# A change to a kernel

A Trainium2 kernel in raw Bass. Each change is traced through the code before it is run; then its result is given, and at the end why.

## The kernel

This version passes the check below. Parts that the changes do not touch are left out, as marked.

~~~python
from contextlib import ExitStack
import concourse.bass as bass
from concourse import mybir
F32 = mybir.dt.float32
F32R = mybir.dt.float32r
BF16 = mybir.dt.bfloat16
U32 = mybir.dt.uint32
I32 = mybir.dt.int32
ALU = mybir.AluOpType
ACT = mybir.ActivationFunctionType
AX_X = mybir.AxisListType.X
P = 128
# ... lines 13 to 15 left out
def xattn_moe_kernel(nc, x, ctx_in, wq_t, wg_t, bg, wkv_t, wo_t, wr, we, be, out):
    B, L, D = x.shape
    S = ctx_in.shape[1]
    E = we.shape[0]
    KT = D // P
    ST = S // P
    TT = L // P
# ... lines 23 to 28 left out
    W = D + 2 * E
    GATES, TOKEN, PADDED = D, D + E, D + E + 1
    ROWS = B * L + P
    PAIRS = 2 * B * L
    M0 = (2 * (B - 1) * L - E * (P - 1) + P - 1) // P
    M_ALL = PAIRS // P + E - 1
# ... lines 35 to 44 stand in the diff
        def sem(name):
            return stack.enter_context(nc.semaphore(name))
        R = sb("R", [P, 2 * E, KT, D], F32R)
# ... lines 48 to 64 left out
        e_raw = wraw[:, 0, :, :]
# ... lines 66 to 72 left out
        be_all = wraw[:, :, :, :].rearrange("p s t d -> p (s t) d")
# ... lines 74 to 76 left out
        zeros = sb("zeros", [P, W])
        bias = sb("bias", [P, D])
        num = sb("num", [P, 2, W])
# ... lines 80 to 82 left out
        x2 = gate
# ... lines 84 to 86 left out
        xn = [r[:, 0:D] for r in rows]
        ident = sb("ident", [P, P])
        before = sb("before", [P, P], BF16)
        ones = sb("ones", [P, P], BF16)
        full = [num[:, 0, 0:P], num[:, 0, P:2 * P]]
        mask = sb("mask", [P, CW])
# ... lines 93 to 98 stand in the diff
        place_p = sb("place_p", [P, P], BF16)
        below = sb("below", [P, E, E])
        stats = sb("stats", [P, 6])
        mv = sb("mv", [P, 2, TT, 2])
        rstd = sb("rstd", [P, 2, TT])
        mhalf = sb("mhalf", [P, TT])
# ... lines 105 to 118 left out
        early_run = sb("early_run", [P, E])
# ... lines 120 to 127 left out
        run = sb("run", [P, E])
# ... lines 129 to 133 left out
        nt = sb("nt", [P, 1 + E])
        tb = sb("tb", [P, E])
        last_t = sb("last_t", [P, 1])
        tile_t = sb("tile_t", [P, M1])
        tile_e = sb("tile_e", [P, M1])
        tile_b = sb("tile_b", [P, M1])
# ... lines 140 to 148 stand in the diff
        kvb = [stack.enter_context(nc.psum_tensor(f"kvb{i}", [P, D], F32)) for i in range(2)]
        marks = gate[:, :, :].rearrange("p t d -> p (t d)").bitcast(BF16)[:, 0:2 * E * P].rearrange("p (t e c) -> p t e c", t=2, e=E)
        late_z = [a[:, :].rearrange("p (k c) -> p k c", k=KT) for a in kvb]
        kvp = kvb[0][:, 0:G * HC].rearrange("p (g c) -> p g c", g=G)
        w_loaded = [sem(f"w_loaded{i}") for i in range(2 * 4 + 3)]
        ctx_first = sem("ctx_first")
        small_loaded, x_loaded, be_loaded = sem("small_loaded"), sem("x_loaded"), sem("be_loaded")
# ... lines 156 to 173 stand in the diff
        PER = {
            "t_c": ST, "h_c": ST, "l_c": ST, "t_x": TT, "h_x": TT, "l_x": TT, "t_a": TT, "h_a": TT, "l_a": TT,
            "t_z": TT, "h_z": TT, "k": ST, "v": ST, "kv": ST, "q": G, "g": TT, "at": TT, "wo": TT,
            "logit": TT, "prefix": TT, "expk": ST, "khat": ST, "v_copied": ST, "kvbd": 1,
            "expq": G, "qhat": G, "biased": TT, "gate": TT, "mean_x": 1, "scale_x": 1, "xn": TT, "ag": TT,
            "x2": TT, "mean_x2": TT, "scale_x2": TT, "x2n": TT, "logit_copied": TT, "gap": TT, "egap": TT, "picked": TT,
            "ranked": TT, "slot": TT,
        }
        SEMS = {name: sem(name) for name in PER}
        def nth(name, b, i):
            return (b + 1) * PER[name] + i + 1
        MOE = {name: sem(name) for name in ("t_m", "h_m", "l_m", "m_done", "y_copied")}
# ... lines 186 to 204 left out
        for step, kind, i in KEYS + QUERIES:
# ... lines 206 to 213 left out
        def place(uses, name, i, second=0):
# ... lines 215 to 225 left out
        for step, kind, i in KEYS:
# ... lines 227 to 233 left out
        START = tiles(0) + [("T", "z", 0), ("T", "z", 1)] + tiles(1) + [("L", "", 0), ("T", "z", 2)] + tiles(2)
# ... lines 235 to 241 left out
        def _(sp):
            srcs = [wkv_t[:, 0:D], wkv_t[:, D:2 * D], wq_t, wg_t, wo_t]
            def load_w_chunks(n):
                for k in range(KT):
                    sp.dma_start(w_raw[n][:, k, :], srcs[n][k * P:(k + 1) * P, :]).then_inc(chunk_loaded(KT * n + k), 16)
            def load_w(n):
                sp.dma_start(w_raw[n], srcs[n].rearrange("(k p) d -> p k d", p=P)).then_inc(chunk_loaded(KT * n), 16)
            def ctx_pair(b, j):
                sp.wait_ge(SEMS["t_c"], nth("t_c", b, 2 * j - 3))
                sp.dma_start(ctx_raw[:, j % 2, :, :],
                             ctx_in[b, 2 * j * P:(2 * j + 2) * P, :].rearrange("(t p) d -> p t d", p=P)).then_inc(ctx_loaded[j % 2], 16)
            def store_x2(b):
                sp.wait_ge(SEMS["x2"], nth("x2", b, TT - 1))
                sp.dma_start(out_rows[bass.ds(b * L, L), :].rearrange("(t p) d -> p t d", p=P), x2[:, :, :]).then_inc(x2_stored, 16)
            def load_x(b):
                sp.dma_start(x_raw, x[b, :, :].rearrange("(t p) d -> p t d", p=P)).then_inc(x_loaded, 16)
            sp.dma_start(ctx_raw[:, 0, 0, :], ctx_in[0, 0:P, :]).then_inc(ctx_first, 16)
            load_w_chunks(WK)
            sp.dma_start(ctx_raw[:, 0, 1, :], ctx_in[0, P:2 * P, :]).then_inc(ctx_loaded[0], 16)
            load_w_chunks(WV)
            sp.dma_start(wr_sb[:, :, :], wr.rearrange("(k p) e -> p k e", p=P)).then_inc(small_loaded, 16)
            sp.dma_start(bias[:, :], bg.rearrange("(a d) -> a d", a=1).broadcast_to((P, D))).then_inc(small_loaded, 16)
# ... lines 264 to 266 left out
            sp.wait_ge(w_low, KT)
            load_w(WO)
            sp.wait_ge(w_low, 2 * KT)
# ... lines 270 to 272 left out
            with sp.Fori(0, B - 1) as b:
                ctx_pair(b + 1, 0)
                ctx_pair(b + 1, 1)
                store_x2(b)
                load_x(b + 1)
# ... lines 278 to 291 stand in the diff
            load_halves(2)
            sp.wait_ge(wx_stored, 16 * 2 * (E - 1))
# ... lines 294 to 301 stand in the diff
            for m in range(XS):
                load_tile(m)
            sp.wait_ge(SEMS["g"], nth("g", B - 1, TT - 1))
            load_halves(4)
            load_halves(5)
            load_tile(XS)
            store_x2(B - 1)
            sp.wait_ge(SEMS["wo"], nth("wo", B - 1, TT - 1))
# ... lines 310 to 324 stand in the diff
                load_tile(m)
        @block.gpsimd
        def _(pool):
            for name in ("scale_x", "scale_x2"):
                pool.sem_inc(SEMS[name], PER[name])
            pool.sem_inc(x2_stored, 16)
            n_step = [0, 0, 0]
            def link(ins):
                n_step[0] += 1
                ins.then_inc(pool_step, 1)
                pool.wait_ge(pool_step, n_step[2] * n_step[1] + n_step[0])
            def passed():
                pool.sem_inc(pool_passed, 1)
            link(nc.gpsimd.memset(zeros[:, :], 0.0))
            nc.gpsimd.memset(zeros[:, PADDED:PADDED + 1], 1.0).then_inc(zeroed, 1)
            link(nc.gpsimd.memset(ident[:, :], 0.0))
            link(nc.gpsimd.affine_select(out=ident[:, :], in_=ident[:, :], compare_op=ALU.not_equal, fill=1.0,
                                         base=0, pattern=[[-1, P]], channel_multiplier=1))
            link(nc.gpsimd.memset(full[1], 1.0))
            nc.gpsimd.memset(vones[:, :, :, HD:HC], 1.0).then_inc(consts, 1)
            nc.gpsimd.memset(mhalf[:, :], -0.5).then_inc(consts, 1)
            nc.gpsimd.memset(nt[:, 0:1], 0.0).then_inc(consts, 1)
            nc.gpsimd.memset(run[:, :], 0.0).then_inc(consts, 1)
            nc.gpsimd.memset(used[:, 0:1], 0.0).then_inc(consts, 1)
            nc.gpsimd.memset(pad_token[:, :], 0.0).then_inc(consts, 1)
            for t in range(TT):
                nc.gpsimd.iota(rows[t][:, TOKEN:TOKEN + 1], pattern=[[0, 1]], base=t * P - L, channel_multiplier=1,
                               allow_small_or_imprecise_dtypes=True).then_inc(consts, 1)
                nc.gpsimd.memset(rows[t][:, PADDED:W], 0.0).then_inc(consts, 1)
            link(nc.gpsimd.iota(token[:, :], pattern=[[P, 2]], base=0, channel_multiplier=1, allow_small_or_imprecise_dtypes=True))
            nc.gpsimd.tensor_copy(token_b[:, :], token[:, :]).then_inc(consts, 1)
# ... lines 356 to 361 stand in the diff
            link(nc.gpsimd.memset(mask[:, 0:P], 0.5))
            link(nc.gpsimd.memset(mask[:, P:CW], 1.0))
            m4 = mask[:, 0:P].rearrange("p (h e) -> p h e", h=HG)
            for ap, pat in ((m4, [[-HD, HG], [0, HD]]), (mask[:, P:CW], [[-HD, HG]])):
                link(nc.gpsimd.affine_select(out=ap, in_=ap, compare_op=ALU.is_ge, fill=0.0, base=0,
                                             pattern=pat, channel_multiplier=1))
                link(nc.gpsimd.affine_select(out=ap, in_=ap, compare_op=ALU.is_ge, fill=0.0, base=HD - 1,
                                             pattern=[[-s, c] for s, c in pat], channel_multiplier=-1))
            link(nc.gpsimd.memset(full[0], 0.0))
            link(nc.gpsimd.affine_select(out=full[0], in_=full[0], compare_op=ALU.is_ge, fill=1.0,
                                         base=0, pattern=[[-1, P]], channel_multiplier=1))
            link(nc.gpsimd.memset(below[:, :, :], 0.0))
            link(nc.gpsimd.affine_select(out=below[:, :, :], in_=below[:, :, :], compare_op=ALU.is_ge, fill=1.0,
                                         base=0, pattern=[[-1, E], [1, E]], channel_multiplier=0))
            nc.gpsimd.tensor_copy(before[:, :], full[0]).then_inc(consts, 1)
            nc.gpsimd.tensor_copy(ones[:, :], full[1]).then_inc(consts, 1)
            link(nc.gpsimd.iota(num[:, 0, 2 * P:3 * P], pattern=[[1, P]], base=0, channel_multiplier=0, allow_small_or_imprecise_dtypes=True))
            nc.gpsimd.tensor_copy(place_p[:, :], num[:, 0, 2 * P:3 * P]).then_inc(consts, 1)
# ... lines 380 to 385 left out
            def scale(k, t0, n, name, b, i):
# ... lines 387 to 389 left out
                nc.gpsimd.tensor_tensor(shift[:, k, t0:t0 + n], shift[:, k, t0:t0 + n], rstd[:, k, t0:t0 + n],
                                        ALU.mult).then_inc(SEMS["scale" + name], 1)
            def load_expert(e, h):
                pool.dma_start(e_raw[:, 2 * h:2 * h + 2, :],
                               we[e, h * 2 * P:(h + 1) * 2 * P, :].rearrange("(k p) f -> p k f", p=P)).then_inc(e_loaded[h], 16)
# ... lines 395 to 429 stand in the diff
            start, per = n_step[0], TT + 1
            with pool.Fori(0, B - 1) as b:
                n_step[1:] = [per, b]
# ... lines 433 to 443 left out
                scale(0, 0, TT, "_x", b + 1, 0)
                scatter(b, 2)
                scatter(b, 3)
                cut_to_dram(2 * b + 3, 1)
# ... lines 448 to 465 stand in the diff
                    pool.wait_ge(x2_stored, 16 * B)
# ... lines 467 to 479 stand in the diff
            for step, kind, i in START:
                if step == "M":
                    if i == M0 + 2:
                        pool.wait_ge(planned, 2)
                    if i >= 2:
                        add_rows(i - 2)
                elif step == "K":
                    scatter(last, i)
# ... lines 488 to 494 stand in the diff
                act.sem_inc(SEMS[name], PER[name])
            act.sem_inc(MOE["h_m"], 2)
            def high_w(u):
                act.wait_ge(chunk_loaded(u), 16)
                nc.scalar.copy(w_hi(u // KT)[:, u % KT, :], w_raw[u // KT][:, u % KT, :]).then_inc(w_high, 1)
# ... lines 500 to 508 left out
            LAST = B - 1
# ... lines 510 to 512 left out
            def norm(k, t, name, b, src):
                nc.scalar.activation(xn[t], src, ACT.Identity, bias=shift[:, k, t:t + 1], scale=rstd[:, k, t:t + 1]).then_inc(SEMS[name], 1)
            def norm_x(b, t, before_):
                act.wait_ge(SEMS["scale_x"], nth("scale_x", b, 0))
# ... lines 517 to 522 stand in the diff
                if t >= 2:
                    act.wait_ge(SEMS["t_a"], nth("t_a", b, t))
                norm(1, t, "x2n", b, x2[:, t, :])
            def keys(b, before_):
                for step, kind, i in KEYS:
                    if before_ is None and (step, i) in CHUNKS and kind in ("", "z"):
# ... lines 529 to 550 left out
            def queries(b):
                for step, kind, i in QUERIES:
# ... lines 553 to 562 left out
                        act.wait_ge(SEMS["qhat"], nth("qhat", b, i - 2)) if i >= 2 else act.wait_ge(SEMS["khat"], nth("khat", b, ST + i - 2))
                        nc.scalar.activation(expq[:, i % 2, :], pj_bank("expq", i)[:, :], ACT.Exp).then_inc(SEMS["expq"], 1)
                    elif step == "G":
# ... lines 566 to 572 stand in the diff
                    act.wait_ge(wx_stored, 16 * 2 * (E - 1))
                act.wait_ge(MOE["m_done"], mth(m - 2))
                nc.scalar.copy(xsT_hi[:, slot, :, :], tp[slot][:, :, :]).then_inc(MOE["h_m"], 1)
            act.wait_ge(zeroed, 1)
            nc.scalar.activation(egap[:, :], zeros[:, 0:1], ACT.Exp)
# ... lines 578 to 586 left out
            def scale_y(m):
                act.wait_ge(MOE["y_copied"], mth(m))
                nc.scalar.activation(y_sb[m % YS], y_sb[m % YS], ACT.Identity, scale=w_sel[:, m % (2 * YS):m % (2 * YS) + 1]).then_inc(y_scaled, 1)
            for step, kind, i in START:
                if step == "T" and kind == "m":
                    high_m(i, i % 2)
# ... lines 593 to 600 stand in the diff
                elif step == "L":
                    exp_gap(LAST, i)
            scale_y(M_ALL - 1)
        @block.vector
        def _(dve):
            for name in ("l_c", "l_x", "l_a", "khat", "kvbd", "qhat", "biased", "mean_x", "ag", "x2", "mean_x2",
                         "logit_copied", "ranked", "gap", "picked", "slot"):
                dve.sem_inc(SEMS[name], PER[name])
            for name in ("l_m", "y_copied"):
                dve.sem_inc(MOE[name], 2)
            n_step = [0, 0, 0]
            def link(ins):
                n_step[0] += 1
                ins.then_inc(dve_step, 1)
                dve.wait_ge(dve_step, n_step[2] * n_step[1] + n_step[0])
            def passed():
                dve.sem_inc(dve_passed, 1)
            def low_w(u):
                dve.wait_ge(w_high, u + 1)
                nc.vector.tensor_tensor(w_lo(u // KT)[:, u % KT, :], w_raw[u // KT][:, u % KT, :], w_hi(u // KT)[:, u % KT, :].bitcast(F32),
                                        ALU.subtract).then_inc(w_low, 1)
            LAST = B - 1
            def low(kind, b, i):
                hi, lo = halves(kind, i)
                dve.wait_ge(SEMS["h_" + kind], nth("h_" + kind, b, i))
                nc.vector.tensor_tensor(lo, tp_bank("l_" + kind, i)[:, :, :], hi.bitcast(F32), ALU.subtract).then_inc(SEMS["l_" + kind], 1)
            def low_m(m, slot):
                dve.wait_ge(MOE["h_m"], mth(m))
                nc.vector.tensor_tensor(xsT_lo[:, slot, :, :], tp[slot][:, :, :], xsT_hi[:, slot, :, :].bitcast(F32), ALU.subtract).then_inc(MOE["l_m"], 1)
# ... lines 630 to 638 left out
            def centre(k, t0, n, name):
                nc.vector.tensor_scalar(shift[:, k, t0:t0 + n], mv[:, k, t0:t0 + n, 0], -1.0, None, ALU.mult)
                nc.vector.tensor_scalar(rstd[:, k, t0:t0 + n], mv[:, k, t0:t0 + n, 1], NORM_EPS, None, ALU.add).then_inc(SEMS[name], 1)
            def pick_two(b, t, bank):
# ... lines 643 to 647 left out
                nc.vector.tensor_tensor(gap[:, :], top[:, 1:2], top[:, 0:1], ALU.subtract).then_inc(SEMS["gap"], 1)
# ... lines 649 to 652 left out
                nc.vector.tensor_tensor(members[:, t % 2, :], both[:, t % 2, 0, :], both[:, t % 2, 1, :], ALU.add).then_inc(SEMS["picked"], 1)
# ... lines 654 to 699 left out
            def attend(b, t):
# ... lines 701 to 707 left out
                dve.wait_ge(SEMS["t_a"], nth("t_a", b, t - 2)) if t >= 2 else dve.wait_ge(SEMS["t_x"], nth("t_x", b, TT - 1))
# ... lines 709 to 715 left out
                nc.vector.scalar_tensor_tensor(num[:, t % 2, 0:D], gate[:, t, :], 1.0, num[:, t % 2, 0:D], ALU.add, ALU.mult).then_inc(SEMS["ag"], 1)
            def residual(b, t):
                dve.wait_ge(SEMS["wo"], nth("wo", b, t))
                nc.vector.tensor_tensor(x2[:, t, :], pj_bank("x2", t)[:, :], x_raw[:, t, :], ALU.add).then_inc(SEMS["x2"], 1)
                dve.wait_ge(SEMS["x2"], nth("x2", b, t))
# ... lines 721 to 724 left out
            def queries(b, planning=()):
                for step, kind, i in QUERIES:
# ... lines 727 to 734 left out
                    elif step == "Q":
                        dve.wait_ge(SEMS["expq"], nth("expq", b, i))
                        nc.vector.scalar_tensor_tensor(qhat[:, i, :], expq[:, i % 2, :], 1.0, qhat[:, i, :],
                                                       ALU.min, ALU.add).then_inc(SEMS["qhat"], 1)
                        next(planning, None) if b is LAST else None
                    elif step == "G":
# ... lines 741 to 744 left out
                        nc.vector.tensor_tensor(gate[:, i, :], pj_bank("biased", i)[:, :], bias[:, :], ALU.add).then_inc(SEMS["biased"], 1)
# ... lines 746 to 750 left out
            def pay(m):
# ... lines 752 to 754 left out
                row = xs_raw[:, m % XS, :]
                nc.vector.tensor_scalar(w_sel[:, n:n + 1], row[:, bass.ds(e + GATES, 1)], 1.0, None, ALU.mult)
                nc.vector.scalar_tensor_tensor(out_idx[:, n:n + 1], pad_token[:, bass.ds(e, 1)], row[:, PADDED:PADDED + 1], row[:, TOKEN:TOKEN + 1],
                                               ALU.mult, ALU.add).then_inc(paid, 1)
            def over(ap, n):
                return ap.rearrange("p (a e) -> p a e", a=1).broadcast_to((P, n, E))
            def each(ap, n):
                return ap.rearrange("p (a e) -> p a e", e=1).broadcast_to((P, ap.shape[1], n))
            def count_tiles(tmp, k0, n, test):
                cmp_ = tmp[:, 0:E * n].rearrange("p (e t) -> p e t", e=E)
                link(nc.vector.tensor_tensor(cmp_, each(run[:, :], n), steps[:, k0:k0 + n].rearrange("p (a t) -> p a t", a=1).broadcast_to((P, E, n)), test))
                link(nc.vector.tensor_reduce(nt[:, 1:1 + E], cmp_, AX_X, ALU.add))
            def first_tiles(tmp):
# ... lines 768 to 783 stand in the diff
                first_tiles(tmp)
# ... lines 785 to 825 stand in the diff
                link(nc.vector.tensor_scalar(early_run[:, :], early_run[:, :], -1.0, float(2 * P), ALU.mult, ALU.add))
                link(nc.vector.tensor_tensor(member_place[:, :, :], early[:, :, :], over(early_run[:, :], 2), ALU.add))
                link(nc.vector.tensor_tensor(early[:, :, :], tokens, early[:, :, :], ALU.subtract))
                link(nc.vector.tensor_tensor(early[:, :, :], early[:, :, :], member_place[:, :, :], ALU.subtract))
                link(nc.vector.scalar_tensor_tensor(list_place[:, :, :], early_members[:, :, :], 0.0, early[:, :, :], ALU.is_equal, ALU.mult))
                link(nc.vector.tensor_tensor(list_place[:, :, :], list_place[:, :, :], member_place[:, :, :], ALU.add))
                dve.wait_ge(x2_stored, 16 * B + 16)
                yield
                for t in range(2):
                    for e in range(E):
                        last = nc.vector.tensor_scalar(marks[:, t, e, :], place_p[:, :], list_place[:, t, e:e + 1], None, ALU.is_equal)
                    last.then_inc(pads_marked, 1)
                    yield
            def find_pads(bank):
                dve.wait_ge(pads_found, 1)
                link(nc.vector.tensor_copy(list_place[:, 0, :], bank[:, 0:E]))
                nc.vector.tensor_tensor(pad_token[:, :], bank[:, E:2 * E], list_place[:, 0, :], ALU.add).then_inc(pads_found, 1)
# ... lines 843 to 848 left out
            dve.wait_ge(consts, N_CONSTS)
            keys(0, None)
            for b in range(B - 1):
                queries(b)
                keys(b + 1, b)
# ... lines 854 to 864 stand in the diff
                    pay(i)
                elif step == "M":
                    copy_y(i)
                    if 9 <= i < 12:
                        next(planning, None)
# ... lines 870 to 878 left out
        def _(pe):
            for name in ("t_c", "t_x", "t_a", "t_z", "k", "v", "kv", "q", "g", "at", "wo", "logit", "prefix"):
                pe.sem_inc(SEMS[name], PER[name])
            for name in ("t_m", "m_done"):
                pe.sem_inc(MOE[name], 2)
            pe.wait_ge(pool_step, 3)
            LAST = B - 1
# ... lines 886 to 897 left out
            def three(bank, s_hi, s_lo, m_hi, m_lo, chunk0=None):
                for k in range(KT):
                    if chunk0 is not None:
                        pe.wait_ge(w_low, chunk0 + k + 1)
# ... lines 902 to 922 left out
            def keys(b, before_):
                for step, kind, i in KEYS:
# ... lines 925 to 934 left out
                    elif step == "P":
# ... lines 936 to 938 left out
                        three(free(PJ_USES, pj, b, "expk" if kind == "k" else "v_copied", i),
                              lambda k: ctxT_hi[:, i % 2, k, :], lambda k: ctxT_lo[:, i % 2, k, :],
                              lambda k: w_hi(w)[:, k, :], lambda k: w_lo(w)[:, k, :],
                              KT * w if before_ is None and i == 0 else None).then_inc(SEMS[kind], 1)
# ... lines 943 to 946 left out
                    elif step == "KV":
                        if before_ is None and i == 0:
                            pe.wait_ge(consts, N_CONSTS)
# ... lines 950 to 958 left out
            def turn_m(m):
                pe.wait_ge(xs_loaded[m % XS], 16 * (m // XS) + 16)
# ... lines 961 to 964 left out
            def queries(b):
                for step, kind, i in QUERIES:
                    if step == "Q":
                        if i == 0:
                            pe.wait_ge(SEMS["l_x"], nth("l_x", b, TT - 1))
# ... lines 970 to 974 left out
                    elif step == "A":
# ... lines 976 to 983 left out
                        last.then_inc(SEMS["at"], 1)
                    elif step == "T" and kind == "c":
                        if b is LAST:
                            pe.wait_ge(SEMS["l_a"], nth("l_a", LAST, 2))
# ... lines 988 to 1000 left out
            pe.wait_ge(w_low, 5 * KT)
            for b in range(B - 1):
                queries(b)
                keys(b + 1, b)
# ... lines 1005 to 1011 stand in the diff
                    return R[:, bass.ds(block_of, 1), k, :].rearrange("p a d -> p (a d)")
                three(pj[slot], lambda k: xsT_hi[:, slot, k, :], lambda k: xsT_lo[:, slot, k, :],
                      lambda k: part(2 * e, k), lambda k: part(2 * e + 1, k)).then_inc(MOE["m_done"], 1)
            pe.wait_ge(planned, 1)
            pe.wait_ge(SEMS["x2"], nth("x2", LAST, 1))
            pe.wait_ge(SEMS["l_a"], nth("l_a", LAST, TT - 1))
            for step, kind, i in START:
                if step == "T" and kind == "m":
                    turn_m(i)
                elif step == "M":
                    if i == M0:
                        pe.wait_ge(planned, 2)
                    expert(i, i % 2)
                elif step == "T":
                    pe.wait_ge(SEMS["x2n"], nth("x2n", LAST, i))
                    pe.wait_ge(SEMS["h_z"], nth("h_z", LAST, i - 2))
                    turn("z", LAST, i, xn[i], late_z[i % 2])
                elif step == "L":
                    pe.wait_ge(SEMS["ranked"], nth("ranked", LAST, i - 2)) if i >= 2 else pe.wait_ge(SEMS["x2"], nth("x2", LAST, 2 + i))
                    logits_of(LAST, i, pj[2 + i % 2])
                elif step == "K":
                    pe.wait_ge(SEMS["logit_copied"], nth("logit_copied", LAST, i))
                    prefix_of(LAST, i, pj[2 + i % 2])
                elif step == "C":
                    pe.wait_ge(pads_marked, 2)
                    pe.wait_ge(SEMS["ranked"], nth("ranked", LAST, 2))
# ... lines 1038 to 1064 left out
~~~

## The check

Each version is built for the chip and then run in the instruction-level simulator with its race detector on. The run must end, and the outputs must be finite and agree with the reference within bounds. A version can fail by a data race, a semaphore race, a deadlock, NaN or inf, wrong values, a read of memory that it has not written, or a refusal by the build. The simulator fills memory that was never written with NaN and refuses most reads of bytes that still belong to an earlier tile. The race detector takes semaphore waits and drains, with what follows from them, as order. Queue order serves between TensorE's matmuls and transposes, except in the row-tile case below; on another engine it does not order a compute instruction's write after an earlier compute instruction's read, whatever the distance. It also counts as data races, when nothing orders them, two engines on one PSUM bank and 32-partition quadrant, reads included; two matmuls from different row tiles of one tiling mode into one bank and quadrant; and two Pool instructions in which different Q7 cores both read or both write the same 16 partitions, the cores being counted from each operand's start partition. A wait on an engine's compute instruction covers its earlier compute instructions. Most reads of SBUF or PSUM bytes last written under another tensor's name are refused, padding included.

## Change 1, to the kernel above

~~~diff
--- before.py
+++ after.py
@@ -35,10 +35,10 @@
     M1 = M_ALL - M0
     STEPS = B * L // P
     assert M0 == 17 and M_ALL == 39
-    xs_dram = nc.dram_tensor("xs", [E * ROWS + P, W], F32, kind="Internal").ap()
+    XS, YS = 4, 4
+    xs_dram = nc.dram_tensor("xs", [E * ROWS + YS * P, W], F32, kind="Internal").ap()
     wx_dram = nc.dram_tensor("we_halves", [E, P, 2 * KT * D], F32, kind="Internal").ap()
     out_rows = out.rearrange("b l d -> (b l) d")
-    XS, YS = 4, 4
     with ExitStack() as stack:
         def sb(name, shape, dt=F32):
             return stack.enter_context(nc.sbuf_tensor(name, shape, dt))
@@ -93,6 +93,9 @@
         wr_sb = sb("wr_sb", [P, KT, E])
         iota8 = sb("iota8", [P, E])
         iota_t = sb("iota_t", [P, M1])
+        free_rows = sb("free_rows", [P, -(-M1 // YS), YS])
+        free_row = free_rows[:, :, :].rearrange("p a s -> p (a s)")[:, 0:M1]
+        spare = sb("spare", [P, YS, 2 * E])
         steps = sb("steps", [P, STEPS])
         token = sb("token", [P, 2])
         token_b = sb("token_b", [P, 2], BF16)
@@ -140,9 +143,6 @@
         tile_expert = sb("tile_expert", [P, M_ALL], I32)
         tile_row = sb("tile_row", [P, M_ALL], I32)
         tile_alone = sb("tile_alone", [P, M_ALL], I32)
-        tile_u = sb("tile_u", [P, M1])
-        tile_o = sb("tile_o", [P, M1])
-        shift_r = sb("shift_r", [P, E])
         pad_row = sb("pad_row", [P, E], I32)
         tp = [stack.enter_context(nc.psum_tensor(f"tp{i}", [P, KT, P], F32)) for i in range(2)]
         pj = [stack.enter_context(nc.psum_tensor(f"pj{i}", [P, D], F32)) for i in range(4)]
@@ -156,18 +156,19 @@
         ctx_loaded = [sem(f"ctx_loaded{i}") for i in range(2)]
         x2_stored = sem("x2_stored")
         scattered = [sem(f"scattered{i}") for i in range(TT)]
-        padded = sem("padded")
+        padded, ends_known = sem("padded"), sem("ends_known")
         xs_loaded = [sem(f"xs_loaded{i}") for i in range(XS)]
         added = [sem(f"added{i}") for i in range(YS)]
         paid, y_scaled = sem("paid"), sem("y_scaled")
         kept, pads_marked, pads_found = sem("kept"), sem("pads_marked"), sem("pads_found")
         e_loaded = [sem(f"e_loaded{i}") for i in range(2)]
-        wx_loaded = [sem(f"wx_loaded{e}") for e in range(1, E)]
         wx_low, wx_stored = sem("wx_low"), sem("wx_stored")
         consts, zeroed = sem("consts"), sem("zeroed")
-        N_CONSTS = 9 + 2 + 2 * TT + 2
+        N_CONSTS = 11 + 2 + 2 * TT + 2
         w_high, w_low = sem("w_high"), sem("w_low")
         e_high, we_ready = sem("e_high"), sem("we_ready")
+        first_loaded = [sem(f"first_loaded{k}") for k in range(KT)]
+        first_high, first_low = sem("first_high"), sem("first_low")
         planned = sem("planned")
         dve_step, pool_step = sem("dve_step"), sem("pool_step")
         dve_passed, pool_passed = sem("dve_passed"), sem("pool_passed")
@@ -278,14 +279,15 @@
                 ctx_pair(b + 1, 2)
                 ctx_pair(b + 1, 3)
             def load_tile(m):
-                row = sp.value_load(tile_row[0:1, m:m + 1], min_val=0, max_val=E * ROWS)
+                row = sp.value_load(tile_row[0:1, m:m + 1], min_val=0, max_val=E * ROWS + (YS - 1) * P)
                 if m >= XS:
                     sp.wait_ge(MOE["t_m"], mth(m - XS))
                     sp.wait_ge(paid, m - XS + 1)
                 sp.dma_start(xs_raw[:, m % XS, :], xs_dram[bass.ds(row, P), :]).then_inc(xs_loaded[m % XS], 16)
             def load_halves(e):
                 sp.wait_ge(wx_stored, 16 * 2 * e)
-                sp.dma_start(R[:, 2 * e:2 * e + 2, :, :].rearrange("p a k d -> p (a k d)").bitcast(F32), wx_dram[e, :, :]).then_inc(wx_loaded[e - 1], 16)
+                sp.wait_ge(we_ready, 16 * e)
+                sp.dma_start(R[:, 2 * e:2 * e + 2, :, :].rearrange("p a k d -> p (a k d)").bitcast(F32), wx_dram[e, :, :]).then_inc(we_ready, 16)
             sp.wait_ge(SEMS["k"], nth("k", B - 1, ST - 1))
             load_halves(1)
             sp.wait_ge(SEMS["v"], nth("v", B - 1, ST - 1))
@@ -294,8 +296,8 @@
             sp.dma_start(be_all[:, 0:4, :], be[0:4, :].rearrange("(a e) d -> a e d", a=1).broadcast_to((P, 4, D))).then_inc(be_loaded, 16)
             sp.wait_ge(SEMS["q"], nth("q", B - 1, G - 1))
             load_halves(3)
-            sp.wait_ge(zeroed, 1)
-            sp.dma_start(xs_dram[E * ROWS:E * ROWS + P, :], zeros[:, :]).then_inc(padded, 16)
+            sp.wait_ge(consts, N_CONSTS)
+            sp.dma_start(xs_dram[E * ROWS:E * ROWS + YS * P, D:W].rearrange("(s p) c -> p s c", p=P), spare[:, :, :]).then_inc(padded, 16)
             sp.wait_ge(planned, 1)
             for t in range(TT):
                 sp.wait_ge(scattered[t], 32 * (B - 1))
@@ -310,15 +312,18 @@
             load_halves(6)
             load_tile(XS + 1)
             load_halves(7)
-            for m in range(XS + 2, 14):
+            for m in range(XS + 2, M0 - 3):
                 load_tile(m)
+            sp.wait_ge(ends_known, 1)
+            for m in range(M0 - 3, M0):
+                for e in range(3 * (m - M0 + 3), min(3 * (m - M0 + 4), E)):
+                    row = sp.value_load(pad_row[0:1, e:e + 1], min_val=0, max_val=E * ROWS - P)
+                    sp.dma_start(xs_dram[bass.ds(row, P), :], zeros[:, :]).then_inc(padded, 16)
+                load_tile(m)
+            for s in range(YS):
+                sp.wait_ge(added[s], 16)
+            sp.wait_ge(padded, 16 * E + 16)
             sp.wait_ge(planned, 2)
-            for e in range(E):
-                row = sp.value_load(pad_row[0:1, e:e + 1], min_val=0, max_val=E * ROWS - P)
-                sp.dma_start(xs_dram[bass.ds(row, P), :], zeros[:, :]).then_inc(padded, 16)
-            for m in range(14, M0):
-                load_tile(m)
-            sp.wait_ge(padded, 16 * (E + 1))
             for t in range(TT):
                 sp.wait_ge(scattered[t], 32 * B)
             for m in range(M0, M_ALL):
@@ -356,6 +361,11 @@
             nc.gpsimd.iota(iota8[:, :], pattern=[[1, E]], base=0, channel_multiplier=0,
                            allow_small_or_imprecise_dtypes=True).then_inc(consts, 1)
             nc.gpsimd.iota(iota_t[:, :], pattern=[[1, M1]], base=0, channel_multiplier=0,
+                           allow_small_or_imprecise_dtypes=True).then_inc(consts, 1)
+            nc.gpsimd.iota(free_rows[:, :, :], pattern=[[0, -(-M1 // YS)], [P, YS]], base=E * ROWS, channel_multiplier=0,
+                           allow_small_or_imprecise_dtypes=True).then_inc(consts, 1)
+            link(nc.gpsimd.memset(spare[:, :, :], 0.0))
+            nc.gpsimd.iota(spare[:, :, E:E + 1], pattern=[[P, YS], [0, 1]], base=0, channel_multiplier=1,
                            allow_small_or_imprecise_dtypes=True).then_inc(consts, 1)
             nc.gpsimd.iota(steps[:, :], pattern=[[P, STEPS]], base=0, channel_multiplier=0,
                            allow_small_or_imprecise_dtypes=True).then_inc(consts, 1)
@@ -395,35 +405,44 @@
             def load_expert_at(e, h):
                 pool.dma_start(e_raw[:, 2 * h:2 * h + 2, :],
                                we[bass.ds(e, 1), h * 2 * P:(h + 1) * 2 * P, :].rearrange("a (k p) f -> p (a k) f", p=P)).then_inc(e_loaded[h], 16)
-            def cut_first(h):
-                ks = slice(2 * h, 2 * h + 2)
-                pool.wait_ge(e_loaded[h], 16)
-                nc.gpsimd.tensor_copy(R[:, 0, ks, :], e_raw[:, ks, :]).then_inc(e_high, 1)
-                pool.wait_ge(e_high, h + 1)
-                nc.gpsimd.tensor_tensor(R[:, 1, ks, :], e_raw[:, ks, :], R[:, 0, ks, :].bitcast(F32),
-                                        ALU.subtract).then_inc(we_ready, 1)
-                pool.wait_ge(we_ready, h + 1)
+            def load_first(k):
+                pool.dma_start(num[:, k % 2, 0:D], we[0, k * P:(k + 1) * P, :]).then_inc(first_loaded[k], 16)
+            def cut_first(k):
+                pool.wait_ge(first_loaded[k], 16)
+                nc.gpsimd.tensor_copy(R[:, 0, k, :], num[:, k % 2, 0:D]).then_inc(first_high, 1)
+                pool.wait_ge(first_high, k + 1)
+                nc.gpsimd.tensor_tensor(R[:, 1, k, :], num[:, k % 2, 0:D], R[:, 0, k, :].bitcast(F32),
+                                        ALU.subtract).then_inc(first_low, 1)
+                pool.wait_ge(first_low, k + 1)
             def cut_to_dram(e, h):
                 ks = slice(2 * h, 2 * h + 2)
                 u = 2 * e - 2 + h
-                pool.wait_ge(e_loaded[h], 16 * e + 16)
+                pool.wait_ge(e_loaded[h], 16 * e)
                 pool.wait_ge(wx_stored, 16 * u)
                 passed()
                 nc.gpsimd.tensor_copy(aux[:, 0:2, :], e_raw[:, ks, :]).then_inc(e_high, 1)
-                pool.wait_ge(e_high, 2 * e + h + 1)
+                pool.wait_ge(e_high, 2 * e + h - 1)
                 nc.gpsimd.tensor_tensor(aux[:, 2:4, :], e_raw[:, ks, :], aux[:, 0:2, :].bitcast(F32),
                                         ALU.subtract).then_inc(wx_low, 1)
                 pool.wait_ge(wx_low, u + 1)
                 passed()
                 pool.dma_start(wx_dram[bass.ds(e, 1), :, :].rearrange("x p (a k d) -> p (x a) k d", a=2, k=KT)[:, :, ks, :],
                                aux[:, :, :].rearrange("p (a k) d -> p a k d", a=2).bitcast(F32)).then_inc(wx_stored, 16)
+            pool.wait_ge(zeroed, 1)
+            for s in range(YS):
+                pool.dma_start(xs_dram[bass.ds(E * ROWS + s * P, P), 0:D], zeros[:, 0:D]).then_inc(added[s], 16)
+            pool.wait_ge(w_low, 2 * KT)
+            pool.wait_ge(consts, N_CONSTS)
+            load_first(0)
+            load_first(1)
+            for k in range(KT):
+                cut_first(k)
+                if k + 2 < KT:
+                    load_first(k + 2)
+            pool.sem_inc(we_ready, 16)
             scale(0, 0, TT, "_x", 0, 0)
             pool.wait_ge(w_low, 5 * KT)
-            load_expert(0, 0)
-            load_expert(0, 1)
-            cut_first(0)
             load_expert(1, 0)
-            cut_first(1)
             load_expert(1, 1)
             cut_to_dram(1, 0)
             cut_to_dram(1, 1)
@@ -448,18 +467,8 @@
                 assert n_step[0] == start + per
             n_step[:] = [start + per * (B - 1), 0, 0]
             last = B - 1
-            def halves_in(e):
-                pool.wait_ge(wx_loaded[e - 1], 16)
-                pool.sem_inc(we_ready, 2)
-            halves_in(1)
             for t in range(TT):
                 scale(1, t, 1, "_x2", last, t)
-            halves_in(2)
-            halves_in(3)
-            halves_in(4)
-            halves_in(5)
-            halves_in(6)
-            halves_in(7)
             def add_rows(m):
                 slot = m % YS
                 if m == 0:
@@ -467,13 +476,10 @@
                 if m == M0:
                     pool.wait_ge(x2_stored, 16 * B + 16)
                 pool.wait_ge(y_scaled, m + 1)
-                if m < 2 * YS:
+                if m >= 1:
+                    alone = pool.value_load(tile_alone[0:1, m:m + 1], min_val=0, max_val=16)
                     for d in range(1, min(m, YS - 1) + 1):
-                        pool.wait_ge(added[(m - d) % YS], 16 * ((m - d) // YS + 1))
-                else:
-                    alone = pool.value_load(tile_alone[0:1, m:m + 1], min_val=0, max_val=16)
-                    for d in range(1, YS):
-                        pool.wait_ge(added[(m - d) % YS], alone + 16 * ((m - d) // YS))
+                        pool.wait_ge(added[(m - d) % YS], alone + 16 * ((m - d) // YS + 1))
                 passed()
                 nc.gpsimd.indirect_dma_start(out=out_rows[:, :], out_offset=bass.IndirectOffsetOnAxis(ap=out_idx[:, m % (2 * YS):m % (2 * YS) + 1], axis=0),
                                              in_=y_sb[slot], in_offset=None, compute_op=ALU.add).then_inc(added[slot], 16)
@@ -488,7 +494,7 @@
             add_rows(M_ALL - 2)
             add_rows(M_ALL - 1)
             for s in range(YS):
-                pool.wait_ge(added[s], 16 * ((M_ALL - 1 - s) // YS + 1))
+                pool.wait_ge(added[s], 16 * ((M_ALL - 1 - s) // YS + 2))
         @block.scalar
         def _(act):
             for name in ("h_c", "h_x", "h_a", "h_z", "expk", "v_copied", "expq", "gate", "xn", "x2n", "egap"):
@@ -517,6 +523,8 @@
                 if before_ is not None:
                     act.wait_ge(scattered[t], 32 * before_ + 32)
                     act.wait_ge(SEMS["t_z"], nth("t_z", before_, t))
+                elif t >= 2:
+                    act.wait_ge(first_low, KT)
                 norm(0, t, "xn", b, x_raw[:, t, :])
             def norm_x2(b, t):
                 act.wait_ge(SEMS["scale_x2"], nth("scale_x2", b, t))
@@ -566,7 +574,12 @@
                         act.wait_ge(SEMS["biased"], nth("biased", b, i))
                         nc.scalar.activation(gate[:, i, :], gate[:, i, :], ACT.Tanh, scale=0.5).then_inc(SEMS["gate"], 1)
                     elif step == "O" and i >= 1:
+                        if b is LAST:
+                            bias_in(i - 1)
                         norm_x2(b, i - 1)
+            def bias_in(t):
+                act.wait_ge(SEMS["x2"], nth("x2", LAST, t))
+                act.dma_start(be_all[:, 4 + t:5 + t, :], be[4 + t:5 + t, :].rearrange("(a e) d -> a e d", a=1).broadcast_to((P, 1, D))).then_inc(be_loaded, 16)
             def high_m(m, slot):
                 act.wait_ge(MOE["t_m"], mth(m))
                 if m == 0:
@@ -593,8 +606,8 @@
                 elif step == "T":
                     high("z", LAST, i, late_z[i % 2])
                     if i == 0:
+                        bias_in(TT - 1)
                         norm_x2(LAST, TT - 1)
-                        act.dma_start(be_all[:, 4:8, :], be[4:8, :].rearrange("(a e) d -> a e d", a=1).broadcast_to((P, 4, D))).then_inc(be_loaded, 16)
                 elif step == "M":
                     if i >= 1:
                         scale_y(i - 1)
@@ -768,16 +781,16 @@
                 sq = tmp[:, 0:E * E].rearrange("p (e f) -> p e f", e=E)
                 link(nc.vector.tensor_tensor(sq, below[:, :, :], over(nt[:, 1:1 + E], E), ALU.mult))
                 link(nc.vector.tensor_reduce(tb[:, :], sq, AX_X, ALU.add))
-            def tiles_of(tmp, m0, T):
+            def tiles_of(tmp, m0, T, place):
                 big = tmp[:, 0:T * E].rearrange("p (t e) -> p t e", t=T)
                 more = tmp[:, T * E:2 * T * E].rearrange("p (t e) -> p t e", t=T)
-                link(nc.vector.tensor_tensor(big, each(iota_t[:, 0:T], E), over(tb[:, :], T), ALU.is_ge))
+                link(nc.vector.tensor_tensor(big, each(place[:, 0:T], E), over(tb[:, :], T), ALU.is_ge))
                 link(nc.vector.tensor_reduce(tile_e[:, 0:T], big, AX_X, ALU.add))
                 link(nc.vector.tensor_scalar(tile_e[:, 0:T], tile_e[:, 0:T], 1.0, None, ALU.subtract))
-                nc.vector.tensor_copy(tile_expert[:, m0:m0 + T], tile_e[:, 0:T])
+                nc.vector.tensor_scalar(tile_expert[:, m0:m0 + T], tile_e[:, 0:T], 0.0, None, ALU.max)
                 link(nc.vector.tensor_tensor(more, big, over(nt[:, 0:E], T), ALU.mult))
                 link(nc.vector.tensor_reduce(tile_b[:, 0:T], more, AX_X, ALU.add))
-                link(nc.vector.tensor_tensor(tile_t[:, 0:T], iota_t[:, 0:T], tile_b[:, 0:T], ALU.subtract))
+                link(nc.vector.tensor_tensor(tile_t[:, 0:T], place[:, 0:T], tile_b[:, 0:T], ALU.subtract))
                 return big, more
             def plan_full(tmp):
                 count_tiles(tmp, 1, STEPS * (B - 1) // B, ALU.is_ge)
@@ -785,41 +798,44 @@
                 link(nc.vector.tensor_scalar(used[:, 1:1 + E], tb[:, :], -1.0, float(M0), ALU.mult, ALU.add))
                 link(nc.vector.scalar_tensor_tensor(used[:, 1:1 + E], used[:, 1:1 + E], 0.0, nt[:, 1:1 + E], ALU.max, ALU.min))
                 yield
-                tiles_of(tmp, 0, M0)
+                tiles_of(tmp, 0, M0, iota_t)
                 nc.vector.tensor_scalar(tile_alone[:, 0:M0], tile_t[:, 0:M0], 0.0, 16.0, ALU.is_equal, ALU.mult)
                 yield
                 link(nc.vector.tensor_scalar(tile_b[:, 0:M0], tile_e[:, 0:M0], float(ROWS), None, ALU.mult))
                 nc.vector.scalar_tensor_tensor(tile_row[:, 0:M0], tile_t[:, 0:M0], float(P), tile_b[:, 0:M0], ALU.mult, ALU.add).then_inc(planned, 1)
                 dve.wait_ge(planned, 1)
             def plan_rest(tmp):
-                nc.vector.scalar_tensor_tensor(pad_row[:, :], iota8[:, :], float(ROWS), run[:, :], ALU.mult, ALU.add)
+                at = 2 * M1 * E
+                iota_r, tile_u, tile_o = [tmp[:, at + i * M1:at + i * M1 + M1] for i in range(3)]
+                shift_r, crowded = tmp[:, at + 3 * M1:at + 3 * M1 + E], tmp[:, at + 3 * M1 + E:at + 3 * M1 + 2 * E + 1]
+                nc.vector.scalar_tensor_tensor(pad_row[:, :], iota8[:, :], float(ROWS), run[:, :], ALU.mult, ALU.add).then_inc(ends_known, 1)
                 count_tiles(tmp, 0, STEPS, ALU.is_gt)
                 link(nc.vector.tensor_tensor(nt[:, 1:1 + E], nt[:, 1:1 + E], used[:, 1:1 + E], ALU.subtract))
                 first_tiles(tmp)
                 link(nc.vector.tensor_tensor(last_t[:, :], tb[:, E - 1:E], nt[:, E:E + 1], ALU.add))
+                link(nc.vector.tensor_scalar(last_t[:, :], last_t[:, :], 1.0, float(M1), ALU.mult, ALU.subtract))
+                link(nc.vector.tensor_scalar(iota_r[:, :], iota_t[:, :], last_t[:, 0:1], None, ALU.add))
                 link(nc.vector.tensor_tensor(shift_e[:, :], used[:, 1:1 + E], used[:, 0:E], ALU.subtract))
                 link(nc.vector.tensor_tensor(shift_e[:, :], shift_e[:, :], nt[:, 0:E], ALU.subtract))
-                link(nc.vector.tensor_tensor(shift_r[:, :], nt[:, 1:1 + E], nt[:, 0:E], ALU.subtract))
+                link(nc.vector.memset(crowded[:, 0:1], 0.0))
+                link(nc.vector.tensor_scalar(crowded[:, 1:1 + E], early_run[:, :], float(P), 16.0, ALU.is_gt, ALU.mult))
+                link(nc.vector.tensor_tensor(shift_r[:, :], crowded[:, 1:1 + E], crowded[:, 0:E], ALU.subtract))
                 yield
-                big, more = tiles_of(tmp, M0, M1)
+                big, more = tiles_of(tmp, M0, M1, iota_r)
                 link(nc.vector.tensor_tensor(more, big, over(shift_r[:, :], M1), ALU.mult))
                 link(nc.vector.tensor_reduce(tile_u[:, :], more, AX_X, ALU.add))
-                link(nc.vector.tensor_tensor(tile_u[:, :], tile_t[:, :], tile_u[:, :], ALU.subtract))
                 link(nc.vector.tensor_scalar(tile_t[:, :], tile_t[:, :], 0.0, 16.0, ALU.is_equal, ALU.mult))
+                link(nc.vector.tensor_tensor(tile_u[:, :], tile_u[:, :], tile_t[:, :], ALU.max))
+                link(nc.vector.tensor_scalar(tile_t[:, :], iota_t[:, :], 0.0, 16.0, ALU.is_equal, ALU.mult))
+                link(nc.vector.tensor_tensor(tile_alone[:, M0:M_ALL], tile_u[:, :], tile_t[:, :], ALU.max))
                 yield
                 link(nc.vector.tensor_tensor(more, big, over(shift_e[:, :], M1), ALU.mult))
                 link(nc.vector.tensor_reduce(tile_o[:, :], more, AX_X, ALU.add))
-                link(nc.vector.tensor_tensor(tile_b[:, :], tile_b[:, :], tile_o[:, :], ALU.add))
-                link(nc.vector.tensor_scalar(tile_b[:, :], tile_b[:, :], 0.0, 16.0, ALU.is_equal, ALU.mult))
-                link(nc.vector.scalar_tensor_tensor(tile_u[:, :], tile_u[:, :], -1.0, tile_b[:, :], ALU.is_ge, ALU.mult))
-                link(nc.vector.tensor_tensor(tile_u[:, :], tile_u[:, :], tile_t[:, :], ALU.max))
-                link(nc.vector.tensor_scalar(tile_t[:, :], iota_t[:, :], last_t[:, 0:1], 16.0, ALU.is_ge, ALU.mult))
-                link(nc.vector.tensor_tensor(tile_alone[:, M0:M_ALL], tile_u[:, :], tile_t[:, :], ALU.max))
-                link(nc.vector.tensor_tensor(tile_t[:, :], iota_t[:, :], tile_o[:, :], ALU.add))
+                link(nc.vector.tensor_tensor(tile_t[:, :], iota_r[:, :], tile_o[:, :], ALU.add))
                 link(nc.vector.tensor_scalar(tile_e[:, :], tile_e[:, :], float(ROWS), None, ALU.mult))
                 link(nc.vector.scalar_tensor_tensor(tile_b[:, :], tile_t[:, :], float(P), tile_e[:, :], ALU.mult, ALU.add))
-                link(nc.vector.tensor_scalar(tile_t[:, :], iota_t[:, :], last_t[:, 0:1], float(E * ROWS), ALU.is_ge, ALU.mult))
-                nc.vector.scalar_tensor_tensor(tile_row[:, M0:M_ALL], tile_b[:, :], float(E * ROWS), tile_t[:, :], ALU.min, ALU.max).then_inc(planned, 1)
+                link(nc.vector.scalar_tensor_tensor(tile_t[:, :], iota_r[:, :], 0.0, free_row[:, :], ALU.is_lt, ALU.mult))
+                nc.vector.tensor_tensor(tile_row[:, M0:M_ALL], tile_b[:, :], tile_t[:, :], ALU.max).then_inc(planned, 1)
                 dve.wait_ge(planned, 2)
             def mark_pads():
                 tokens = token[:, :].rearrange("p (t e) -> p t e", e=1).broadcast_to((P, 2, E))
@@ -854,11 +870,12 @@
             queries(B - 1, plan_full(khat[:, 0, :]))
             def copy_y(m):
                 dve.wait_ge(MOE["m_done"], mth(m))
+                if m == 0:
+                    dve.wait_ge(be_loaded, 16 * (1 + TT))
                 if m >= YS:
-                    dve.wait_ge(added[m % YS], 16 * (m // YS))
+                    dve.wait_ge(added[m % YS], 16 * (m // YS + 1))
                 nc.vector.tensor_tensor(y_sb[m % YS], pj[m % 2][:, :], be_all[:, bass.ds(chosen[m], 1), :].rearrange("p a d -> p (a d)"), ALU.add).then_inc(MOE["y_copied"], 1)
-            dve.wait_ge(be_loaded, 32)
-            planning, marking = plan_rest(bias), mark_pads()
+            planning, marking = plan_rest(bias[:, :]), mark_pads()
             for step, kind, i in START:
                 if step == "T" and kind == "m":
                     low_m(i, i % 2)
@@ -1005,7 +1022,7 @@
             queries(B - 1)
             def expert(m, slot):
                 e = pe.value_load(tile_expert[0:1, m:m + 1], min_val=0, max_val=E - 1)
-                pe.wait_ge(we_ready, 2 * e + 2)
+                pe.wait_ge(we_ready, 16 * e + 16)
                 pe.wait_ge(MOE["l_m"], mth(m))
                 pe.wait_ge(MOE["y_copied"], mth(m - 2))
                 def part(block_of, k):
~~~

### Trace

1. The diff, in order.
- `xs_dram` grows to `E*ROWS + YS*P` rows. `free_rows` and `spare` are added; `tile_u`, `tile_o` and `shift_r` move into scratch.
- Semaphores: `ends_known`, `first_loaded`, `first_high` and `first_low` are added, `wx_loaded` goes, and `N_CONSTS` rises by 2.
- Pool: two new iotas and a memset. Expert 0 is cut through `num`. Spare rows' columns 0:D are zeroed on `added[s]`. `e_loaded`/`e_high` counts shift, `halves_in` goes, and `add_rows` waits change.
- ACT: `first_low` wait and `bias_in`. DVE: spare tiles come first, new `tile_alone`, moved `be_loaded` wait. PE: `we_ready` in sixteens.

2. Constants. Outside the 2·TT row fills, the old increments are vones, mhalf, nt, run, used, pad_token, token_b, iota8, iota_t, steps, before, ones and place_p: 13 = 9+2+2. `free_rows` and `spare` add 2, giving 11+2+2. The spare memset is linked before the iota over its column E. The count closes.

3. Sizes. M0 = 17 and M_ALL = 39 give M1 = 22; TT = 4 and B = 4 fit. `free_rows` is 6·4 = 24 columns, of which 22 are used, with values `E*ROWS + P*(i%4)`. The last spare row is E·ROWS+511 and the bound is E·ROWS+384 plus P rows, so it fits. `spare` has 2E = 16 columns, equal to W−D. Column E is TOKEN, and the gate and PADDED columns are zero. All W columns of the spare rows are therefore written.

4. Scratch in `bias`: 2·22·8 = 352, three 22s reach 418, shift_r 426, crowded 435. This fits if D is 512, as one-bank `pj` and KT = 4 imply. Later writers are linked, and `copy_y` does not touch `bias`.

5. Expert 0. `load_first(0)` follows `pool.wait_ge(consts, N_CONSTS)`, so the copies out of `full` and `num[:, 0, 2P:3P]` are done. `load_first(2)` follows `pool.wait_ge(first_low, 1)`, so the slot is free. ACT's `elif t >= 2: act.wait_ge(first_low, KT)` guards later writers, if `rows[2:4]` lie in `num`; that definition is left out. Whether R blocks 0 and 1 are free at `w_low` = 2·KT depends on left-out declarations and is not decided here.

6. Expert 1 and on: `e_loaded` 16·e gives 16 for e = 1. `e_high` is 2e+h−1 = 1, 2. `u` remains 0, 1. These agree with the removed expert-0 increments.

7. `we_ready`: Pool raises 16 after `first_low`. `load_halves(1)` waits 16 and raises to 32; `load_halves(7)` waits 112 and raises to 128. `expert` waits 16e+16. Only one increment is open at a time, so no mixture can meet a wait.

8. Bias rows. `bias_in(t)` waits for `x2(LAST,t)`; one SP load and four ACT loads total 80, and `copy_y(0)` waits `16 * (1 + TT)`. A total needs no order between its parts.

9. Plan. `last_t` becomes total−22 and `iota_r` = i+total−22, whose last value is total−1. A negative place makes `big` all zero, tile_e −1, expert `max(-1,0)` = 0, and row max(negative, free_row) = free_row. The first real tile has iota_r 0 and tile_t 0, so it is alone. Four successive spare tiles name disjoint tokens. The first tile from M0 is alone through `iota_t == 0`. Where marking changes `early_run` relative to `crowded` stands in left-out lines.

10. Pads. DVE raises `ends_known` in the first `next(planning)` at M 9. SP waits for it after `load_tile(13)`, before tile 14. Tiles up to 13 are already issued, so DVE can get there. Pad loads split 3, 3, 2; padded totals 16·E+16. No cycle is seen.

11. `added`. The new first user is `pool.dma_start(xs_dram[...], zeros[:, 0:D]).then_inc(added[s], 16)`. No wait on `added[s]` precedes `add_rows(s)` for s < 4: `copy_y` waits only for `m >= YS`, and `add_rows(0)` waits on `x2_stored` and `y_scaled`. Is the zero fill then known to be complete when `add_rows(0)` adds its own 16?

12. At m = 1, d = 1 the wait is `alone + 16 * ((m - d) // YS + 1)`. With a second tile of the same expert, tile_t is 1, alone is 0 and the value is 16 on `added[0]`. At that point the fill (16) and `add_rows(0)` (16) have both been issued. Either, or a mixture, can meet 16. If alone is 16 the value is 32, a total, and is exact. About 384 members per expert in three batches makes a non-first tile among 1 to 3 likely. The same holds at m = 5, d = 2, which waits 16 on `added[3]`.

13. Could something else order the fill? Pool later waits on `first_loaded` and `wx_stored`, DMAs issued after the fills on its queue. The Trainium skill's DMA page says two DMAs through the same engine are not ordered, and warns that two in flight sharing one semaphore let a wait pass on mixed increments. So that path gives no order. The check's rule about an engine's earlier instructions does not plainly cover DMA completions.

14. Does data go wrong from it? SP's `sp.wait_ge(added[s], 16)` alone proves nothing about the fill. However, `copy_y(4)` to `copy_y(7)` wait 32 on slots 0 to 3, reachable only when fill and first add are both complete. `load_tile(16)` follows `paid` ≥ 13; whether that pay follows those copies depends on the left-out START order, though slot reuse suggests it. Values should survive, because the early waits of 16 are not needed for collision safety. The defect is in the semaphore's order.

15. Later counts: tile q of a slot ends at 16·(q+2). `copy_y(m)` waits 16·(m//4+1), the end of tile m−4. The final waits use +2. From the second trip on, each increment is issued after the former is waited for.

16. Weighing. Shapes, counts, planning and the `we_ready` chain close. The remaining fault is `added[s]`: the fill and the first accumulate are unordered, and a wait of 16 can be met by either. The forecast is a semaphore race at the first non-alone wait, moderated by the possibility that the detector takes one Pool queue's completions in order.

Verdict before the run: it fails with a semaphore race (chance of passing: 45 in 100).

### Result

The version passed the check. It also gave the right result on a Trainium2 chip.

## Why change 1 passed

A near version failed with a data race:

~~~text
RaceCondition: Single-core race (core 0)
READ(out_0_dram) without proper synchronization with prior op WRITE(out_0_dram) that updates added2 to 160, but this READ only waited on added2 >= 144. Both are SDMA packets (numbered per (queue, engine) ring, over the whole run, in the order their producers registered them): prior is packet #102 on SWDGE queue 0 (qPoolDynamic) engine 14; current is packet #103 on SWDGE queue 0 (qPoolDynamic) engine 14: same ring (engine 14), but no packet from #102 up to (not including) #103 carries DMB, and a bit on the later packet itself orders nothing before it. Remedy: DMB on the earlier packet (or one b [cut]
[cut]
~~~

From that version to this one (the hunks that bear on the fault; 6 others are left out):

~~~diff
--- before.py
+++ after.py
@@ -36,8 +36,8 @@
     STEPS = B * L // P
     assert M0 == 17 and M_ALL == 39
-    xs_dram = nc.dram_tensor("xs", [E * ROWS + P, W], F32, kind="Internal").ap()
+    XS, YS = 4, 4
+    xs_dram = nc.dram_tensor("xs", [E * ROWS + YS * P, W], F32, kind="Internal").ap()
     wx_dram = nc.dram_tensor("we_halves", [E, P, 2 * KT * D], F32, kind="Internal").ap()
     out_rows = out.rearrange("b l d -> (b l) d")
-    XS, YS = 4, 4
     with ExitStack() as stack:
         def sb(name, shape, dt=F32):
@@ -94,4 +94,7 @@
         iota8 = sb("iota8", [P, E])
         iota_t = sb("iota_t", [P, M1])
+        free_rows = sb("free_rows", [P, -(-M1 // YS), YS])
+        free_row = free_rows[:, :, :].rearrange("p a s -> p (a s)")[:, 0:M1]
+        spare = sb("spare", [P, YS, 2 * E])
         steps = sb("steps", [P, STEPS])
         token = sb("token", [P, 2])
@@ -281,5 +280,5 @@
                 ctx_pair(b + 1, 3)
             def load_tile(m):
-                row = sp.value_load(tile_row[0:1, m:m + 1], min_val=0, max_val=E * ROWS)
+                row = sp.value_load(tile_row[0:1, m:m + 1], min_val=0, max_val=E * ROWS + (YS - 1) * P)
                 if m >= XS:
                     sp.wait_ge(MOE["t_m"], mth(m - XS))
@@ -298,4 +297,6 @@
             sp.wait_ge(SEMS["q"], nth("q", B - 1, G - 1))
             load_halves(3)
+            sp.wait_ge(consts, N_CONSTS)
+            sp.dma_start(xs_dram[E * ROWS:E * ROWS + YS * P, D:W].rearrange("(s p) c -> p s c", p=P), spare[:, :, :]).then_inc(padded, 16)
             sp.wait_ge(planned, 1)
             for t in range(TT):
@@ -361,4 +362,9 @@
                            allow_small_or_imprecise_dtypes=True).then_inc(consts, 1)
             nc.gpsimd.iota(iota_t[:, :], pattern=[[1, M1]], base=0, channel_multiplier=0,
+                           allow_small_or_imprecise_dtypes=True).then_inc(consts, 1)
+            nc.gpsimd.iota(free_rows[:, :, :], pattern=[[0, -(-M1 // YS)], [P, YS]], base=E * ROWS, channel_multiplier=0,
+                           allow_small_or_imprecise_dtypes=True).then_inc(consts, 1)
+            link(nc.gpsimd.memset(spare[:, :, :], 0.0))
+            nc.gpsimd.iota(spare[:, :, E:E + 1], pattern=[[P, YS], [0, 1]], base=0, channel_multiplier=1,
                            allow_small_or_imprecise_dtypes=True).then_inc(consts, 1)
             nc.gpsimd.iota(steps[:, :], pattern=[[P, STEPS]], base=0, channel_multiplier=0,
@@ -425,5 +431,5 @@
             pool.wait_ge(zeroed, 1)
             for s in range(YS):
-                pool.dma_start(xs_dram[bass.ds(E * ROWS + s * (P // YS), P // YS), :], zeros[s * (P // YS):(s + 1) * (P // YS), :]).then_inc(added[s], 16)
+                pool.dma_start(xs_dram[bass.ds(E * ROWS + s * P, P), 0:D], zeros[:, 0:D]).then_inc(added[s], 16)
             pool.wait_ge(w_low, 2 * KT)
             pool.wait_ge(consts, N_CONSTS)
@@ -776,14 +782,14 @@
                 link(nc.vector.tensor_tensor(sq, below[:, :, :], over(nt[:, 1:1 + E], E), ALU.mult))
                 link(nc.vector.tensor_reduce(tb[:, :], sq, AX_X, ALU.add))
-            def tiles_of(tmp, m0, T):
+            def tiles_of(tmp, m0, T, place):
                 big = tmp[:, 0:T * E].rearrange("p (t e) -> p t e", t=T)
                 more = tmp[:, T * E:2 * T * E].rearrange("p (t e) -> p t e", t=T)
-                link(nc.vector.tensor_tensor(big, each(iota_t[:, 0:T], E), over(tb[:, :], T), ALU.is_ge))
+                link(nc.vector.tensor_tensor(big, each(place[:, 0:T], E), over(tb[:, :], T), ALU.is_ge))
                 link(nc.vector.tensor_reduce(tile_e[:, 0:T], big, AX_X, ALU.add))
                 link(nc.vector.tensor_scalar(tile_e[:, 0:T], tile_e[:, 0:T], 1.0, None, ALU.subtract))
-                nc.vector.tensor_copy(tile_expert[:, m0:m0 + T], tile_e[:, 0:T])
+                nc.vector.tensor_scalar(tile_expert[:, m0:m0 + T], tile_e[:, 0:T], 0.0, None, ALU.max)
                 link(nc.vector.tensor_tensor(more, big, over(nt[:, 0:E], T), ALU.mult))
                 link(nc.vector.tensor_reduce(tile_b[:, 0:T], more, AX_X, ALU.add))
-                link(nc.vector.tensor_tensor(tile_t[:, 0:T], iota_t[:, 0:T], tile_b[:, 0:T], ALU.subtract))
+                link(nc.vector.tensor_tensor(tile_t[:, 0:T], place[:, 0:T], tile_b[:, 0:T], ALU.subtract))
                 return big, more
             def plan_full(tmp):
@@ -805,4 +814,6 @@
                 first_tiles(tmp)
                 link(nc.vector.tensor_tensor(last_t[:, :], tb[:, E - 1:E], nt[:, E:E + 1], ALU.add))
+                link(nc.vector.tensor_scalar(last_t[:, :], last_t[:, :], 1.0, float(M1), ALU.mult, ALU.subtract))
+                link(nc.vector.tensor_scalar(iota_r[:, :], iota_t[:, :], last_t[:, 0:1], None, ALU.add))
                 link(nc.vector.tensor_tensor(shift_e[:, :], used[:, 1:1 + E], used[:, 0:E], ALU.subtract))
                 link(nc.vector.tensor_tensor(shift_e[:, :], shift_e[:, :], nt[:, 0:E], ALU.subtract))
@@ -811,17 +822,19 @@
                 link(nc.vector.tensor_tensor(shift_r[:, :], crowded[:, 1:1 + E], crowded[:, 0:E], ALU.subtract))
                 yield
-                big, more = tiles_of(tmp, M0, M1)
+                big, more = tiles_of(tmp, M0, M1, iota_r)
                 link(nc.vector.tensor_tensor(more, big, over(shift_r[:, :], M1), ALU.mult))
                 link(nc.vector.tensor_reduce(tile_u[:, :], more, AX_X, ALU.add))
                 link(nc.vector.tensor_scalar(tile_t[:, :], tile_t[:, :], 0.0, 16.0, ALU.is_equal, ALU.mult))
+                link(nc.vector.tensor_tensor(tile_u[:, :], tile_u[:, :], tile_t[:, :], ALU.max))
+                link(nc.vector.tensor_scalar(tile_t[:, :], iota_t[:, :], 0.0, 16.0, ALU.is_equal, ALU.mult))
                 link(nc.vector.tensor_tensor(tile_alone[:, M0:M_ALL], tile_u[:, :], tile_t[:, :], ALU.max))
                 yield
                 link(nc.vector.tensor_tensor(more, big, over(shift_e[:, :], M1), ALU.mult))
                 link(nc.vector.tensor_reduce(tile_o[:, :], more, AX_X, ALU.add))
-                link(nc.vector.tensor_tensor(tile_t[:, :], iota_t[:, :], tile_o[:, :], ALU.add))
+                link(nc.vector.tensor_tensor(tile_t[:, :], iota_r[:, :], tile_o[:, :], ALU.add))
                 link(nc.vector.tensor_scalar(tile_e[:, :], tile_e[:, :], float(ROWS), None, ALU.mult))
                 link(nc.vector.scalar_tensor_tensor(tile_b[:, :], tile_t[:, :], float(P), tile_e[:, :], ALU.mult, ALU.add))
-                link(nc.vector.tensor_scalar(tile_t[:, :], iota_t[:, :], last_t[:, 0:1], float(E * ROWS), ALU.is_ge, ALU.mult))
-                nc.vector.scalar_tensor_tensor(tile_row[:, M0:M_ALL], tile_b[:, :], float(E * ROWS), tile_t[:, :], ALU.min, ALU.max).then_inc(planned, 1)
+                link(nc.vector.scalar_tensor_tensor(tile_t[:, :], iota_r[:, :], 0.0, free_row[:, :], ALU.is_lt, ALU.mult))
+                nc.vector.tensor_tensor(tile_row[:, M0:M_ALL], tile_b[:, :], tile_t[:, :], ALU.max).then_inc(planned, 1)
                 dve.wait_ge(planned, 2)
             def mark_pads():
~~~

The riskiest spot is the accumulating scatter of spare tiles. Each `indirect_dma_start` with `compute_op=ALU.add` reads and rewrites rows of `out`. The Trainium skill's DMA page says an accumulate beside another on the same bytes needs a semaphore wait.

The near version's READ waited for `added2` at 144, while the WRITE raises it to 160. With the fill counted, 160 is `add_rows(34)`; the reader, likely tile 35, waited with `alone` 0. Its trailing spare tiles all load row `E*ROWS`. That fill came from `zeros`, whose `PADDED` column is 1.0, so every `out_idx` was `pad_token` of one expert. Its `tile_alone` flagged later spare tiles only if that expert was `crowded`, and the wait at 144 shows that it was 0 here.

Here `spare` has PADDED 0 and TOKEN `s*P + p`, and `free_row` steps through four blocks. Four successive spare tiles therefore name disjoint tokens. The fifth reuses a slot, and `dve.wait_ge(added[m % YS], 16 * (m // YS + 1))` orders that. Spare tiles now stand first: `iota_t == 0` makes tile `M0` wait for the tiles before it, and `tile_t == 0` makes the first real tile wait for all three tiles before it.

The trace in hindsight. Step 13 went wrong. It cited "two DMAs through the same engine are not ordered" and stopped there. That warning concerns a later DMA with no completion wait. The same page says each participating engine's increment is strongly ordered after every earlier write from that engine, and that SWDGE posts from all 16 engines.

Pool runs `pool.wait_ge(first_loaded[k], 16)` after issuing the four fills on its own queue. By that rule the full 16 covers the fills, data and increments alike, long before `add_rows(0)`. So step 12's mixture at 16 cannot arise: the fill has already supplied it. That the checker credits this path is likely; the run shows only no semaphore race.

Step 11's question is thereby answered yes: the fill is complete before `add_rows(0)`. Steps 12 and 16 fall with step 13. So do two sentences of step 14: that SP's wait of 16 proves nothing about the fill, although only the fill can have supplied the first 16, and that the defect is in the semaphore's order. The passing version has the lines they blame, but not the fault. Step 9 noted disjoint tokens and the alone flags, which is the real protection, but left out reuse after four tiles, closed by `copy_y`'s wait.

To carry over. When idle tiles of an accumulating scatter are added or moved, list the rows each names and check that any two sharing a row are separated by a full completion wait. Before calling a shared DMA semaphore a race, look for a full wait on a later SWDGE DMA of the same queue.
